# A change to a kernel

A Trainium2 kernel in raw Bass. Each change is traced through the code before it is run; then its result is given, and at the end why.

## The inputs

From the reference program:

~~~python
kernel_name = 'mk_flamingo_gated_d2_seqx_r4_841d1a'
~~~

The reference program's inputs, by name, type and shape:

~~~text
x: float32 [16, 256, 256]
ctx_1024: float32 [16, 77, 256]
g_xattn: float32 [2]
g_ffn: float32 [2]
L0_xattn_Wq: float32 [256, 256]
L0_xattn_bq: float32 [256]
L0_xattn_Wk: float32 [256, 16]
L0_xattn_bk: float32 [16]
L0_xattn_Wv: float32 [256, 16]
L0_xattn_bv: float32 [16]
L0_ffn_ln_gamma: float32 [256]
L0_ffn_ln_beta: float32 [256]
L0_ffn_mu: float32 [256, 16, 16]
L0_ffn_scale: float32 [1]
L0_ffn_w1: float32 [16, 256, 64]
L0_ffn_b1: float32 [16, 64]
L0_ffn_w2: float32 [16, 64, 256]
L0_ffn_b2: float32 [16, 256]
L1_xattn_w1: float32 [256, 1024]
L1_xattn_b1: float32 [1024]
L1_xattn_w2: float32 [1024, 256]
L1_xattn_b2: float32 [256]
L1_xattn_g1: float32 [256]
L1_xattn_beta1: float32 [256]
L1_xattn_g2: float32 [256]
L1_xattn_beta2: float32 [256]
L1_xattn_g3: float32 [256]
L1_xattn_beta3: float32 [256]
L1_ffn_gate_w: float32 [8, 256]
L1_ffn_W1: float32 [8, 384, 256]
L1_ffn_W2: float32 [8, 256, 192]
L1_ffn_Ws1: float32 [768, 256]
L1_ffn_Ws2: float32 [256, 384]
~~~

## The kernel

This version passes the check below. Parts that the changes do not touch are left out, as marked.

~~~python
from contextlib import ExitStack
import concourse.bass as bass
from concourse import mybir
F32 = mybir.dt.float32
F32R = mybir.dt.float32r
F16 = mybir.dt.float16
BF16 = mybir.dt.bfloat16
U32 = mybir.dt.uint32
ALU = mybir.AluOpType
ACT = mybir.ActivationFunctionType
AX = mybir.AxisListType
P = 128
NB, S, D = 16, 256, 256
TT = S // P
KD = D // P
L = 77
G, HD = 16, 16
UG = 8
# ... lines 19 to 22 left out
NE1, H1 = 8, 192
SH = 384
SC = SH // P
CW = 2 * D + D
XW = 2 * 2 * H1 + 2 * D
TB = 512
NBLK = NB * S // TB
BT = TB // P
NT = NB * S // P
TOKENS = NB * S
XT = 2 * NT + NE1 - 1
ROW = D + 2
ROWS = NE1 * TOKENS + 14 * P
# ... lines 36 to 39 left out
    def __init__(self, sem, per=1, step=1):
        self.sem, self.per, self.step = sem, per, step
def need(eng, sig, b, count=None):
# ... lines 43 to 46 left out
def reuse(eng, sig, b, count=None):
# ... lines 48 to 56 left out
    first = names.split()[0]
    return part.rearrange(f"p a {names} -> p (a {first}) {names[2:]}")
def reuse2(eng, sig, b, count=None):
# ... lines 60 to 82 left out
class Kernel:
# ... lines 84 to 86 left out
    def sb(self, ctx, name, shape, dt=F32):
        return ctx.enter_context(self.nc.sbuf_tensor(name, shape, dt))
    def ps(self, ctx, name, shape, dt=F32):
        return ctx.enter_context(self.nc.psum_tensor(name, shape, dt))
    def sig(self, ctx, name, per=1, step=1):
        sem = ctx.enter_context(self.nc.semaphore(name))
        self.used.append(sem.num)
        return Signal(sem, per, step)
# ... lines 95 to 105 left out
        self.sorted_rows = nc.dram_tensor("sorted_rows", [ROWS, ROW], F32, kind="Internal").ap()
        self.expert_out = nc.dram_tensor("expert_out", [2 * TOKENS, D], F32, kind="Internal").ap()
        with ExitStack() as whole:
            self.X = self.sb(whole, "x_all", [P, NB, TT, D])
            self.ident = self.sb(whole, "ident", [P, P])
            self.gates = self.sb(whole, "gates", [P, 4])
            self.minus_half = self.sb(whole, "minus_half", [P, 4])
# ... lines 113 to 142 left out
        first = 0 if e % 2 else SC * CW
# ... lines 144 to 146 left out
        X, CT, SL, ident = self.X, self.CT, self.SL, self.ident
        sb = lambda n, s, d=F32: self.sb(c, n, s, d)
        sig = lambda n, per=1, step=1: self.sig(c, n, per, step)
# ... lines 150 to 202 left out
        psA = self.ps(c, "ps_small_a", [P, 512])
        psS = self.ps(c, "ps_scores", [P, 2, 512])
        psT = self.ps(c, "ps_probT", [P, UG, P])
        psB = psT[:, UG // 2:UG, :].rearrange("p g q -> p (g q)")
        psR = self.ps(c, "ps_turned", [P, 512])
# ... lines 208 to 217 left out
        zt_mm, zt_ev, q_mm, q_ev = sig("zt_mm"), sig("zt_ev"), sig("q_mm"), sig("q_ev")
# ... lines 219 to 433 left out
            def combine(b):
                need(act, nm_done, b, 1)
                reuse(act, ct_mm, b)
                reuse(act, rec_done, b, 1)
                for t in range(TT):
                    ins_ = act.activation(comb[:, t, :], psL[:, t, :], ACT.Exp, bias=negmax[:, 0, t:t + 1],
                                          accum_out=esum[:, 0, t:t + 1])
                ins_.then_inc(ce_done.sem, 1)
# ... lines 442 to 489 left out
            def stats(b, src, bs, st, readers):
                reuse(dve, readers, b)
                alone(dve)
                for t in range(TT):
                    last = dve.bn_stats(bs[:, t, :], src[:, t, :])
                last.then_inc(st.sem, 1)
# ... lines 496 to 672 left out
            def logits(b):
                need(pe, xut_ev, b)
                reuse(pe, sl_ev, b)
                for t in range(TT):
                    for k in range(KD):
                        last = mm(psL[:, t, :], xuT[:, k, t * P:(t + 1) * P], mu_unit[:, k, :], k == 0, k == KD - 1)
                last.then_inc(lg_mm.sem, 1)
# ... lines 680 to 705 left out
        sb = lambda n, s, d=F32: self.sb(c, n, s, d)
        sig = lambda n, per=1, step=1: self.sig(c, n, per, step)
# ... lines 708 to 713 left out
        wst_in, wh_done, wl_done, rows_in = sig("wst_in", 1, 16), sig("wh_done"), sig("wl_done"), sig("rows_in", 1, 16)
# ... lines 715 to 768 left out
            def hidden(e):
                if e >= 2:
                    pe.wait_ge(h_ev.sem, e - 1)
                for k in range(KD):
                    last = pe.matmul(psH[e % 2][:, 0:NB * NS0], w1[:, k, e // 2, :], SL[:, k, :, e * NS0:(e + 1) * NS0],
                                     start=(k == 0), stop=(k == KD - 1))
                last.then_inc(h_mm.sem, 1)
# ... lines 776 to 788 left out
    def phase_c(self, c):
        nc, ins = self.nc, self.ins
        X, CT, SL, ident = self.X, self.CT, self.SL, self.ident
        sb = lambda n, s, d=F32: self.sb(c, n, s, d)
        sig = lambda n, per=1, step=1: self.sig(c, n, per, step)
        ISQ = float(D) ** -0.5
        YW = D + 2
        w1h, w1l, w2h, w2l, fb1, rows = self.f1h, self.f1l, self.f2h, self.f2l, self.fb1, self.rows
        cmask = sb("causal", [P, P])
        nmr = sb("minus_mean_rstd", [P, TT])
# ... lines 799 to 813 left out
        hf = sb("f_hidden", [P, 2, 2, S])
        hh, hl = sb("f_hidden_hi", [P, 2, 2, S], F32R), sb("f_hidden_lo", [P, 2, 2, S], F32R)
# ... lines 816 to 823 left out
        psT = self.ps(c, "c_turned", [P, 512])
# ... lines 825 to 840 left out
        h_mm, h_ev, hh_done, hl_done, f2_mm = sig("c_h_mm", 4), sig("c_h_ev", 4), sig("hh_done", 4), sig("hl_done", 4), sig("f2_mm", 4)
        r3_done, x3_done = sig("r3_done"), sig("x3_done")
        SELF, CROSS, MLP, LAST = range(4)
# ... lines 844 to 895 left out
            def rstd(name, b):
                l = lns[name]
                need(pool, l["mvd"], b)
                alone(pool)
                pool.tensor_scalar(l["rs"][:], l["mv"][:, :, 1], LN_EPS, None, ALU.add).then_inc(l["rss"].sem, 1)
                need(pool, l["rss"], b, 1)
                pool.tensor_tensor(l["rs"][:], l["rs"][:], self.minus_half[:, 0:TT], ALU.pow).then_inc(l["rss"].sem, 1)
# ... lines 903 to 915 left out
            def hidden_hi(b, q):
                need(pool, h_ev, b, q + 1)
                if q < 2:
                    reuse(pool, f2_mm, b, q + 3)
                else:
                    need(pool, f2_mm, b, q - 1)
                alone(pool)
                pool.tensor_copy(hh[:, q % 2], hf[:, q % 2]).then_inc(hh_done.sem, 1)
# ... lines 924 to 987 left out
            def stats(name, b, src):
                l = lns[name]
                reuse(dve, l["done"], b)
                alone(dve)
                for t in range(TT):
                    last = dve.bn_stats(l["bs"][:, t, :], src[:, t, :])
                last.then_inc(l["st"].sem, 1)
# ... lines 995 to 1000 left out
                last.then_inc(l["mvd"].sem, 1)
# ... lines 1002 to 1075 left out
            def hidden_lo(b, q):
                need(dve, hh_done, b, q + 1)
                dve.tensor_tensor(hl[:, q % 2], hf[:, q % 2], hh[:, q % 2].bitcast(F32), ALU.subtract).then_inc(hl_done.sem, 1)
# ... lines 1079 to 1125 left out
        def _(pe):
# ... lines 1127 to 1205 left out
            def mlp_out(b, q):
# ... lines 1207 to 1209 left out
                for j in range(2):
                    c_ = 2 * q + j
                    for t in range(TT):
                        cols = slice(t * P, (t + 1) * P)
# ... lines 1214 to 1219 left out
    def phase_d(self, c):
        nc, ins, ident = self.nc, self.ins, self.ident
        sb = lambda n, s, d=F32: self.sb(c, n, s, d)
        sig = lambda n, per=1, step=1: self.sig(c, n, per, step)
        X = self.X[:].rearrange("p (j a) t d -> p j (a t) d", j=NBLK)
        Y = self.out.rearrange("(j a) (t p) d -> p j (a t) d", p=P, j=NBLK)
        sorted_rows, expert_out = self.sorted_rows, self.expert_out
        early = self.early
        sh, sl = sb("s_weights_hi", [P, SC, CW], F32R), sb("s_weights_lo", [P, SC, CW], F32R)
        eh, el = sb("x_weights_hi", [P, NE1, XW], F32R), sb("x_weights_lo", [P, NE1, XW], F32R)
        router = sb("router", [P, KD, P])
        experts, token = sb("experts", [P, NE1]), sb("token", [P, NT])
        rung, tile_f = sb("rung", [P, NT]), sb("tile_f", [P, XT])
        base = sb("expert_base", [P, NE1])
        beforeb, onesb = sb("before", [P, P], BF16), sb("ones_b", [P, P], BF16)
        zn = sb("m_z", [P, 3, BT, ROW])
# ... lines 1236 to 1241 stand in the diff
        pick = sb("pick", [P, 2, BT, NE1])
        hits = sb("hits", [P, BT, NE1], BF16)
        place, picked = sb("place", [P, BT, NE1]), sb("place_picked", [P, 2, BT, NE1])
# ... lines 1245 to 1247 left out
        owner, gone = sb("tile_owner", [P, XT]), sb("tiles_gone", [P, XT])
        owner_i, row_f, row_i = sb("tile_expert", [P, XT], mybir.dt.int32), sb("tile_row_f", [P, XT]), sb("tile_row", [P, XT], mybir.dt.int32)
        aim, aim_i = sb("aim_f", [P, 6]), sb("aim", [P, 6], U32)
        tsum, gw = sb("top_sum", [P, NT]), sb("top_gated", [P, NT, 2])
        sg, hf = sb("silu", [P, 2, TB]), sb("m_hidden", [P, 2, TB])
        hh, hl = sb("m_hidden_hi", [P, 3, TB], F32R), sb("m_hidden_lo", [P, 3, TB], F32R)
        before, numbers = hf[:, 0, 0:P], hf[:, 1, :].bitcast(mybir.dt.int32)
        experts_i, token_i, rung_i, tile_i = (numbers[:, n * P:n * P + size] for n, size in enumerate((NE1, NT, NT, XT)))
# ... lines 1256 to 1262 stand in the diff
        xU = psG
        xH = psU
        xY = psA[:].rearrange("p (s a) d -> p s a d", s=2)
        xZ = (psT[:, 0:KD * P].rearrange("p (k q) -> p k q", q=P), psR[:, 0:KD, :])
        filled, made = sig("m_filled"), sig("m_made")
        gate_in, stage_in = sig("m_router_in", 1, 16), [sig(f"m_stage_in{j}", 1, 16) for j in range(2)]
        wsh_done, wsl_done, weh_done, wel_done = sig("m_wsh"), sig("m_wsl"), sig("m_weh"), sig("m_wel")
        st, mvd, rss, zn_done = sig("m_st"), sig("m_mvd"), sig("m_rss"), sig("m_zn")
        zt_mm, zf_ev, zh_done, zl_done, r_mm = sig("m_zt_mm"), sig("m_zf"), sig("m_zh"), sig("m_zl"), sig("m_r_mm")
        top_done, idx_done, pick_done, hits_done = sig("m_top"), sig("m_idx"), sig("m_pick"), sig("m_hits")
        tag_done, rank_mm, place_done, slot_done = sig("m_tag"), sig("m_rank_mm"), sig("m_place"), sig("m_slot")
        sent = [sig(f"m_sent{j}", 1, 16) for j in range(3)]
# ... lines 1275 to 1292 stand in the diff
            sp.wait_ge(filled.sem, 1)
            sp.dma_start(router[:, :, 0:NE1], ins["gate_wT"].rearrange("(k p) e -> p k e", p=P)).then_inc(gate_in.sem, 16)
            for e in range(1, NE1):
                if e == 1:
                    sp.wait_ge(wsl_done.sem, SC)
                else:
                    sp.wait_ge(wel_done.sem, e - 1)
                sp.dma_start(self.stage_expert(e), ins["expert_chunks"][:, e]).then_inc(stage_in[e % 2].sem, 16)
            for j in range(3):
                sp.wait_ge(sent[j].sem, 16 * 2 * BT * len(range(j, NBLK, 3)))
# ... lines 1303 to 1370 stand in the diff
                act.copy(sh[:, n, :], self.stage_shared(n)).then_inc(wsh_done.sem, 1)
            def expert_hi(e):
# ... lines 1373 to 1438 stand in the diff
                act.wait_ge(xt_mm.sem, i + 1)
                if i >= 2:
                    act.wait_ge(xu_mm.sem, i - 1)
                act.copy(zh[:, i % 2, :, 0:P], xZ[i % 2]).then_inc(xh_done.sem, 1)
# ... lines 1443 to 1447 left out
            def x_hi(i):
# ... lines 1449 to 1451 left out
                act.copy(hh[:, i % 3, 0:2 * P], xH[:, i % 2, 0:2 * P]).then_inc(xhh_done.sem, 1)
            def x_out(i):
                act.wait_ge(xd_mm.sem, i + 1)
                if i >= 3:
                    act.wait_ge(xo_out[i % 3].sem, 16 * (i // 3))
                act.copy(xo[:, i % 3, :], xY[:, i % 2, 0, :]).then_inc(xo_ev.sem, 1)
# ... lines 1458 to 1463 stand in the diff
                    x_zhi(i + 2)
                if i >= 2:
# ... lines 1466 to 1487 stand in the diff
                dve.wait_ge(wsh_done.sem, n + 1)
                dve.tensor_tensor(sl[:, n, :], self.stage_shared(n), sh[:, n, :].bitcast(F32), ALU.subtract).then_inc(wsl_done.sem, 1)
            def expert_lo(e):
                dve.wait_ge(weh_done.sem, e + 1)
                dve.tensor_tensor(el[:, e, :], self.stage_expert(e), eh[:, e, :].bitcast(F32), ALU.subtract).then_inc(wel_done.sem, 1)
            def stats(f):
                alone(dve)
                for t in range(BT):
                    last = dve.bn_stats(bs[:, f * BT + t, :], X[:, f, t, :])
                last.then_inc(st.sem, 1)
                dve.wait_ge(st.sem, f + 1)
                alone(dve)
                for t in range(BT):
                    last = dve.bn_aggr(mv[:, f * BT + t, :], bs[:, f * BT + t, :])
                last.then_inc(mvd.sem, 1)
            def top_two(f):
# ... lines 1504 to 1520 left out
                last.then_inc(pick_done.sem, 1)
                dve.wait_ge(pick_done.sem, f + 1)
# ... lines 1523 to 1530 stand in the diff
                dve.wait_ge(rank_mm.sem, f + 1)
                dve.tensor_tensor(place[:], ranks[:, 0:BT, :], spread(base[:].rearrange("p (a e) -> p a e", a=1), 1, BT), ALU.add)\
                   .then_inc(place_done.sem, 1)
                dve.wait_ge(place_done.sem, 4 * f + 1)
                dve.tensor_tensor(base[:], ranks[:, BT, :], base[:], ALU.add).then_inc(place_done.sem, 1)
# ... lines 1536 to 1538 left out
                dve.tensor_reduce(slot_f[:], picked[:], AX.X, ALU.add).then_inc(place_done.sem, 1)
                dve.wait_ge(place_done.sem, 4 * f + 4)
                if f >= 2:
# ... lines 1542 to 1562 stand in the diff
                                                    in1=X[:, b, part, :], op0=ALU.mult, op1=ALU.add)
                last.then_inc(res_done.sem, 1)
            def tile_table():
# ... lines 1566 to 1568 left out
                dve.tensor_tensor(tri[:], spread(experts[:].rearrange("p (e a) -> p e a", a=1), 2, NE1),
                                  spread(experts[:].rearrange("p (a e) -> p a e", a=1), 1, NE1), ALU.is_ge).then_inc(t_step.sem, 1)
# ... lines 1571 to 1597 left out
                dve.tensor_tensor(topd[:], top[:], spread(top[:, :, 0:1], 2, 8), ALU.subtract).then_inc(table.sem, 1)
# ... lines 1599 to 1603 left out
            dve.tensor_copy(token[:], token_i).then_inc(made.sem, 1)
            dve.wait_ge(made.sem, 1)
# ... lines 1606 to 1646 stand in the diff
                dve.tensor_scalar(aim_i[:, i % 6:i % 6 + 1], aim[:, i % 6:i % 6 + 1], 2.0, float(TOKENS), ALU.add, ALU.mult)\
                   .then_inc(aim_done.sem, 1)
            def x_zlo(i):
                dve.wait_ge(xh_done.sem, i + 1)
                dve.tensor_tensor(zl[:, i % 2, :, 0:P], xZ[i % 2], zh[:, i % 2, :, 0:P].bitcast(F32), ALU.subtract).then_inc(xl_done.sem, 1)
# ... lines 1652 to 1677 left out
            dve.tensor_reduce(tsum[:], topd[:], AX.X, ALU.add).then_inc(gate_w.sem, 1)
            dve.wait_ge(gate_w.sem, 1)
            dve.reciprocal(tsum[:], tsum[:]).then_inc(gate_w.sem, 1)
            dve.wait_ge(gate_w.sem, 2)
            dve.scalar_tensor_tensor(out=gw[:], in0=topd[:, :, 0:2], scalar=self.gates[:, 3:4],
# ... lines 1683 to 1716 stand in the diff
            pe.wait_ge(made.sem, 2)
            def turn_z(f, k):
                if k == 0:
                    pe.wait_ge(zn_done.sem, f + 1)
# ... lines 1721 to 1727 left out
            def logits(f):
                pe.wait_ge(zf_ev.sem, 2 * (f + 1))
                if f >= 1:
                    pe.wait_ge(idx_done.sem, 2 * f)
                for t in range(BT):
                    for k in range(KD):
                        last = pe.matmul(psR[:, t, :], zf[:, k, t * P:(t + 1) * P], router[:, k, :], start=(k == 0), stop=(k == KD - 1))
                last.then_inc(r_mm.sem, 1)
            def ranks(f):
# ... lines 1737 to 1740 left out
                pe.matmul(out(0, BT), beforeb[:], hits[:].rearrange("p t e -> p (t e)"), start=True, stop=False, skip_group_check=True)
                for t in range(BT):
# ... lines 1743 to 1807 stand in the diff
                out = xU[:, i % 2, 0:2 * H1]
                pick_w = lambda w, a, b_: w[:, bass.ds(e, 1), a:b_].rearrange("p a n -> p (a n)")
                for k in range(KD):
                    cols = (k * 2 * H1, (k + 1) * 2 * H1)
# ... lines 1812 to 1815 left out
            def x_hturn(i):
                pe.wait_ge(xm_done.sem, i + 1)
                if i >= 2:
                    pe.wait_ge(xhl_done.sem, i - 1)
# ... lines 1820 to 1826 stand in the diff
                out = xY[:, i % 2, 0, :]
                pick_w = lambda w, a, b_: w[:, bass.ds(e, 1), a:b_].rearrange("p a n -> p (a n)")
                whole, half = (XW - 2 * D, XW - D), (XW - D, XW)
                pe.matmul(out, hh[:, i % 3, 0:P], pick_w(eh, *whole), start=True, stop=False)
                pe.matmul(out, hl[:, i % 3, 0:P], pick_w(eh, *whole), start=False, stop=False)
# ... lines 1832 to 1842 stand in the diff
                    x_down(i - 2)
# ... lines 1844 to 1867 stand in the diff
    return ap.broadcast_to(shape)
def at2(tensor, b):
# ... lines 1870 to 1872 left out
def layout(inputs):
# ... lines 1874 to 1888 left out
    up = d.pop("L1_ffn_W1").transpose(2, 0, 1).reshape(KD, P, NE1, 2 * H1)
    down = d.pop("L1_ffn_W2").transpose(2, 0, 1)
# ... lines 1891 to 1894 left out
def kernel(**inputs):
# ... lines 1896 to 1899 left out
    ins = {name: nc.dram_tensor(name, a.shape, mybir.dt.from_np(a.dtype), kind="ExternalInput").ap()
# ... lines 1901 to 1904 left out
~~~

## The check

Each version is built for the chip and then run in the instruction-level simulator with its race detector on. The run must end, and the outputs must be finite and agree with the reference within bounds. A version can fail by a data race, a semaphore race, a deadlock, NaN or inf, wrong values, a read of memory that it has not written, or a refusal by the build. The simulator fills memory that was never written with NaN and refuses most reads of bytes that still belong to an earlier tile.

## Change 1, to the kernel above

~~~diff
--- before.py
+++ after.py
@@ -1236,6 +1236,7 @@
         zf = sb("m_zT", [P, KD, TB])
         zh, zl = sb("m_zT_hi", [P, 2, KD, TB], F32R), sb("m_zT_lo", [P, 2, KD, TB], F32R)
         bs, mv = sb("m_bs", [P, NT, 6]), sb("m_mv", [P, NT, 2])
+        halves = sb("minus_halves", [P, 2 * BT])
         rs, nmr = sb("m_rs", [P, NT]), sb("m_minus_mean_rstd", [P, NT])
         top, topd = sb("top", [P, NT, 8]), sb("top_under", [P, NT, 8])
         idx, idxf = sb("top_idx", [P, BT, 8], U32), sb("top_idx_f", [P, BT, 2])
@@ -1256,7 +1257,7 @@
         xo = early[:, 0:3 * D].rearrange("p (s d) -> p s d", d=D)
         past = early[:, 3 * D:3 * D + XT * NE1].rearrange("p (i e) -> p i e", e=NE1)
         rungs = early[:, 3 * D + XT * NE1:3 * D + (XT + NT) * NE1].rearrange("p (e n) -> p e n", n=NT)
-        back = early[:, 0:2 * 2 * BT * D].rearrange("p (s i t d) -> p s i t d", s=2, i=2, d=D)
+        back = early[:, 0:2 * 2 * BT * D].rearrange("p (s i n) -> p s i n", s=2, i=2)
         psG, psU = self.ps(c, "m_gate", [P, 2, TB]), self.ps(c, "m_up", [P, 2, TB])
         psA = self.ps(c, "m_acc", [P, BT, D])
         psT, psR = self.ps(c, "m_turned", [P, TB]), self.ps(c, "m_router", [P, BT, P])
@@ -1275,18 +1276,19 @@
         up_mm, silu_ev, mul_done, hh_done, hl_done, dn_mm, res_done = (sig(f"m_{n}") for n in ("up_mm", "silu", "mul", "hh", "hl", "dn_mm", "res"))
         t_step = sig("m_table_step")
         table, gate_exp, gate_w = sig("m_table"), sig("m_gate_exp"), sig("m_gate_w")
-        xz_in = [sig(f"x_z_in{j}", 1, 16) for j in range(3)]
+        xz_in = [sig(f"x_z_in{j}", 1, 16) for j in range(BT)]
         aim_f_done, aim_done = sig("x_aim_f"), sig("x_aim")
         xt_mm, xh_done, xl_done, xu_mm, xs_ev, xm_done = (sig(f"x_{n}") for n in ("zt_mm", "zh", "zl", "up_mm", "silu", "mul"))
         xht_mm, xhh_done, xhl_done, xd_mm, xo_ev = (sig(f"x_{n}") for n in ("ht_mm", "hh", "hl", "dn_mm", "out_ev"))
         xo_out = [sig(f"x_sent{j}", 1, 16) for j in range(3)]
-        back_in, sum_done, o_out = [sig(f"m_back_in{j}", 1, 16) for j in range(2)], sig("m_sum", 2), sig("m_o_out", 1, 16)
-        FIRST = [b for b in range(NBLK) if b % 2 == 0]
-        LAST = [b for b in range(NBLK) if b % 2 == 1]
-        def shared_at(b):
-            return b // 2 if b % 2 == 0 else len(FIRST) + b // 2
-        def bank_at(b, n):
-            return shared_at(b) * SC + n
+        back_in = [[sig(f"m_back_in{i}{j}", 1, 16) for j in range(2)] for i in range(2)]
+        sum_done, o_out = sig("m_sum", 2), sig("m_o_out", 1, 16)
+        FIRST, LAST = [0, 1, 3, 4, 6, 7], [2, 5]
+        TURN = FIRST + LAST
+        BESIDE = len(FIRST) * SC
+        def units(s):
+            return [u for u in range(2 * s - 1, 2 * s + 1) if u >= 0] if s < NBLK else list(range(2 * NBLK - 1, BESIDE))
+        kept = expert_out.rearrange("(i j p t) d -> p i j (t d)", i=2, j=NBLK, p=P)
         block = c.enter_context(nc.Block())
         @block.sync
         def _(sp):
@@ -1303,68 +1305,74 @@
             sp.wait_ge(table.sem, 3)
             for i in range(XT):
                 r = sp.value_load(row_i[0:1, i:i + 1], min_val=0, max_val=ROWS - P)
-                if i >= 3:
-                    sp.wait_ge(xt_mm.sem, i - 2)
-                    sp.wait_ge(aim_f_done.sem, i - 2)
-                sp.dma_start(zn[:, i % 3, 0, :], sorted_rows[bass.ds(r, P), :]).then_inc(xz_in[i % 3].sem, 16)
+                if i >= BT:
+                    sp.wait_ge(xt_mm.sem, i - BT + 1)
+                    sp.wait_ge(aim_f_done.sem, i - BT + 1)
+                sp.dma_start(zn[:, 0, i % BT, :], sorted_rows[bass.ds(r, P), :]).then_inc(xz_in[i % BT].sem, 16)
             sp.wait_ge(wel_done.sem, NE1)
             for j in range(3):
                 sp.wait_ge(xo_out[j].sem, 16 * len(range(j, XT, 3)))
-            rows = expert_out.rearrange("(i j t p) d -> p j i t d", i=2, j=NBLK, p=P)
-            for b in range(NBLK):
-                if b >= 2:
-                    sp.wait_ge(sum_done.sem, 2 * (b - 1))
-                for i in range(2):
-                    sp.dma_start(back[:, b % 2, i], rows[:, b, i]).then_inc(back_in[b % 2].sem, 16)
-                if b >= 1:
-                    sp.wait_ge(sum_done.sem, 2 * b)
-                    sp.dma_start(Y[:, b - 1], X[:, b - 1]).then_inc(o_out.sem, 16)
+            for c_, b in enumerate(TURN):
+                if c_ >= 2:
+                    sp.wait_ge(sum_done.sem, 2 * (c_ - 2) + 1)
+                sp.dma_start(back[:, c_ % 2, 0], kept[:, 0, b]).then_inc(back_in[0][c_ % 2].sem, 16)
+                if c_ >= 1:
+                    sp.wait_ge(sum_done.sem, 2 * c_)
+                    sp.dma_start(Y[:, TURN[c_ - 1]], X[:, TURN[c_ - 1]]).then_inc(o_out.sem, 16)
             sp.wait_ge(sum_done.sem, 2 * NBLK)
-            sp.dma_start(Y[:, NBLK - 1], X[:, NBLK - 1]).then_inc(o_out.sem, 16)
+            sp.dma_start(Y[:, TURN[-1]], X[:, TURN[-1]]).then_inc(o_out.sem, 16)
             sp.wait_ge(o_out.sem, 16 * NBLK)
         @block.gpsimd
         def _(pool):
             pool.memset(router[:], 0.0)
             pool.memset(onesb[:], 1.0)
+            pool.memset(halves[:], -0.5)
             pool.memset(before, 1.0)
             pool.iota(experts_i, pattern=[[1, NE1]], base=0, channel_multiplier=0)
-            pool.iota(token_i, pattern=[[P, NT]], base=-2 * TOKENS, channel_multiplier=1)
+            pool.iota(token_i, pattern=[[TB, NBLK], [1, BT]], base=-2 * TOKENS, channel_multiplier=BT)
             pool.iota(rung_i, pattern=[[P, NT]], base=0, channel_multiplier=0)
             pool.iota(tile_i, pattern=[[1, XT]], base=0, channel_multiplier=0).then_inc(filled.sem, 1)
             pool.wait_ge(filled.sem, 1)
             pool.affine_select(out=before, in_=before, compare_op=ALU.is_ge, fill=0.0, base=-1,
                                pattern=[[1, P]], channel_multiplier=-1).then_inc(filled.sem, 1)
-            def rstd(f):
-                cols = slice(f * BT, (f + 1) * BT)
-                pool.wait_ge(mvd.sem, f + 1)
+            def rstd(h):
+                cols = slice(2 * h * BT, 2 * (h + 1) * BT)
+                pool.wait_ge(mvd.sem, 2 * (h + 1))
                 alone(pool)
                 pool.tensor_scalar(rs[:, cols], mv[:, cols, 1], LN_EPS, None, ALU.add).then_inc(rss.sem, 1)
-                pool.wait_ge(rss.sem, 4 * f + 1)
-                pool.tensor_tensor(rs[:, cols], rs[:, cols], self.minus_half[:, 0:BT], ALU.pow).then_inc(rss.sem, 1)
-                pool.wait_ge(rss.sem, 4 * f + 2)
+                pool.wait_ge(rss.sem, 4 * h + 1)
+                pool.tensor_tensor(rs[:, cols], rs[:, cols], halves[:], ALU.pow).then_inc(rss.sem, 1)
+                pool.wait_ge(rss.sem, 4 * h + 2)
                 alone(pool)
                 pool.tensor_tensor(nmr[:, cols], mv[:, cols, 0], rs[:, cols], ALU.mult).then_inc(rss.sem, 1)
-                pool.wait_ge(rss.sem, 4 * f + 3)
+                pool.wait_ge(rss.sem, 4 * h + 3)
                 alone(pool)
                 pool.tensor_scalar(nmr[:, cols], nmr[:, cols], -1.0, None, ALU.mult).then_inc(rss.sem, 1)
             rstd(0)
             rstd(1)
             for s in range(NBLK):
-                if s + 2 < NBLK:
-                    rstd(s + 2)
                 pool.wait_ge(slot_done.sem, s + 1)
-                pool.wait_ge(tag_done.sem, 2 * (s + 1))
+                pool.wait_ge(tag_done.sem, s + 1)
                 for i in range(2):
                     for t in range(BT):
                         pool.indirect_dma_start(out=sorted_rows[:, :], in_=zn[:, s % 3, t, :], in_offset=None,
                                                 out_offset=bass.IndirectOffsetOnAxis(ap=slot_i[:, s % 2, i, t:t + 1], axis=0))\
                             .then_inc(sent[s % 3].sem, 16)
+                if s in (0, 2):
+                    rstd(s // 2 + 2)
             for i in range(XT):
                 pool.wait_ge(aim_done.sem, i + 1)
                 pool.wait_ge(xo_ev.sem, i + 1)
                 pool.indirect_dma_start(out=expert_out[:, :], in_=xo[:, i % 3, :], in_offset=None,
                                         out_offset=bass.IndirectOffsetOnAxis(ap=aim_i[:, i % 6:i % 6 + 1], axis=0),
                                         bounds_check=2 * TOKENS - 1, oob_is_err=False).then_inc(xo_out[i % 3].sem, 16)
+            for j in range(3):
+                pool.wait_ge(xo_out[j].sem, 16 * len(range(j, XT, 3)))
+            pool.wait_ge(wel_done.sem, NE1)
+            for c_, b in enumerate(TURN):
+                if c_ >= 2:
+                    pool.wait_ge(sum_done.sem, 2 * (c_ - 2) + 2)
+                pool.dma_start(back[:, c_ % 2, 1], kept[:, 1, b]).then_inc(back_in[1][c_ % 2].sem, 16)
         @block.scalar
         def _(act):
             def shared_hi(n):
@@ -1373,66 +1381,67 @@
                 if e >= 1:
                     act.wait_ge(stage_in[e % 2].sem, 16 * ((e + 1) // 2))
                 act.copy(eh[:, e, :], self.stage_expert(e)).then_inc(weh_done.sem, 1)
-            def apply(f, use):
-                act.wait_ge(rss.sem, 4 * (f + 1))
-                if use >= 3:
-                    act.wait_ge(sent[f % 3].sem, 16 * 2 * BT * (f // 3))
+            def apply(f, slot):
+                act.wait_ge(rss.sem, 4 * (f // 2 + 1))
                 for t in range(BT):
                     n = f * BT + t
-                    last = act.activation(zn[:, use % 3, t, 0:D], X[:, f, t, :], ACT.Identity, bias=nmr[:, n:n + 1], scale=rs[:, n:n + 1])
-                last.then_inc(zn_done.sem, 1)
+                    last = act.activation(zn[:, slot, t, 0:D], X[:, f, t, :], ACT.Identity, bias=nmr[:, n:n + 1], scale=rs[:, n:n + 1])
+                return last
+            def rows_in(f):
+                if f >= 3:
+                    act.wait_ge(sent[f % 3].sem, 16 * 2 * BT * (f // 3))
+                act.copy(zn[:, f % 3, :, D:D + 1], token[:, f * BT:(f + 1) * BT].rearrange("p (t a) -> p t a", a=1))
+                apply(f, f % 3).then_inc(zn_done.sem, 1)
             def zf_out(f, k):
                 act.wait_ge(zt_mm.sem, 2 * f + k + 1)
                 if k == 0 and f >= 1:
                     act.wait_ge(r_mm.sem, f)
-                    act.wait_ge(zl_done.sem, (f + 1) // 2)
+                    act.wait_ge(zl_done.sem, len([b for b in FIRST if b < f]))
                 act.copy(zf[:, k, :], psT[:]).then_inc(zf_ev.sem, 1)
             def z_hi(b):
                 act.wait_ge(zf_ev.sem, 2 * (b + 1))
-                at_ = shared_at(b)
-                if at_ >= 2:
-                    act.wait_ge(up_mm.sem, (at_ - 1) * SC)
-                act.copy(zh[:, at_ % 2], zf[:]).then_inc(zh_done.sem, 1)
-            def silu(b, n):
-                m = bank_at(b, n)
+                j = FIRST.index(b)
+                if j >= 2:
+                    act.wait_ge(up_mm.sem, (j - 1) * SC)
+                act.copy(zh[:, j % 2], zf[:]).then_inc(zh_done.sem, 1)
+            def silu(m):
                 act.wait_ge(up_mm.sem, m + 1)
                 if m >= 2:
                     act.wait_ge(mul_done.sem, m - 1)
-                act.activation(sg[:, m % 2, :], psG[:, n % 2, :], ACT.Silu).then_inc(silu_ev.sem, 1)
-            def hidden_hi(b, n):
-                m = bank_at(b, n)
+                act.activation(sg[:, m % 2, :], psG[:, m % 2, :], ACT.Silu).then_inc(silu_ev.sem, 1)
+            def hidden_hi(m):
                 act.wait_ge(mul_done.sem, m + 1)
                 if m >= 3:
                     act.wait_ge(dn_mm.sem, m - 2)
-                act.copy(hh[:, n, :], hf[:, m % 2, :]).then_inc(hh_done.sem, 1)
+                act.copy(hh[:, m % 3, :], hf[:, m % 2, :]).then_inc(hh_done.sem, 1)
+            act.wait_ge(made.sem, 2)
+            rows_in(0)
+            rows_in(1)
             for n in range(SC):
                 shared_hi(n)
-            apply(0, 0)
-            apply(1, 1)
             zf_out(0, 0)
             zf_out(0, 1)
             z_hi(0)
             expert_hi(0)
             for s in range(NBLK + 1):
-                b = (s - 1) // 2 * 2
+                first, *others = units(s)
                 if s + 1 < NBLK:
                     zf_out(s + 1, 0)
-                if s >= 1:
-                    silu(b, 0 if s % 2 else 2)
+                silu(first)
                 if s + 1 < NBLK:
                     zf_out(s + 1, 1)
-                    if s % 2:
+                    if s + 1 in FIRST:
                         z_hi(s + 1)
-                if s >= 1:
-                    hidden_hi(b, 0 if s % 2 else 2)
-                if s % 2:
-                    silu(b, 1)
+                hidden_hi(first)
+                for m in others:
+                    silu(m)
+                    hidden_hi(m)
                 if s + 2 < NBLK:
-                    apply(s + 2, s + 2)
-                if s % 2:
-                    hidden_hi(b, 1)
-                if 1 <= s + 1 < NE1:
+                    rows_in(s + 2)
+                if s + 1 < NE1:
                     expert_hi(s + 1)
+            act.wait_ge(sent[2].sem, 16 * 2 * BT * 2)
+            apply(LAST[0], 2).then_inc(zn_done.sem, 1)
             act.wait_ge(table.sem, 3)
             act.activation(topd[:], topd[:], ACT.Exp).then_inc(gate_exp.sem, 1)
             def x_zhi(i):
@@ -1458,6 +1467,9 @@
             x_zhi(0)
             x_zhi(1)
             for i in range(XT + 2):
+                if i == BT:
+                    act.wait_ge(sent[1].sem, 16 * 2 * BT * 3)
+                    apply(LAST[1], 1).then_inc(zn_done.sem, 1)
                 if i < XT:
                     x_silu(i)
                 if i + 2 < XT:
@@ -1466,22 +1478,18 @@
                     x_out(i - 2)
                 if 1 <= i <= XT:
                     x_hi(i - 1)
-            def z_turned(b, k):
-                q = b // 2
+            def z_turned(q, k):
+                j = len(FIRST) + q
                 act.wait_ge(zt_mm.sem, 2 * NBLK + 2 * q + k + 1)
-                if k == 0:
-                    act.wait_ge(up_mm.sem, (shared_at(b) - 1) * SC)
-                act.copy(zh[:, shared_at(b) % 2, k, :], (psT[:], psR[:].rearrange("p t q -> p (t q)"))[k]).then_inc(zh_done.sem, 1)
-            apply(1, 0)
-            for b in LAST:
-                z_turned(b, 0)
-                z_turned(b, 1)
-                if b + 2 < NBLK:
-                    act.wait_ge(zt_mm.sem, 2 * NBLK + 2 * (b // 2) + 2)
-                    apply(b + 2, (b // 2 + 1) % 3)
-                for n in range(SC):
-                    silu(b, n)
-                    hidden_hi(b, n)
+                act.copy(zh[:, j % 2, k, :], (psT[:], psR[:].rearrange("p t q -> p (t q)"))[k]).then_inc(zh_done.sem, 1)
+            z_turned(0, 0)
+            z_turned(0, 1)
+            for m in range(BESIDE, NBLK * SC):
+                silu(m)
+                hidden_hi(m)
+                if m == BESIDE:
+                    z_turned(1, 0)
+                    z_turned(1, 1)
         @block.vector
         def _(dve):
             def shared_lo(n):
@@ -1523,8 +1531,6 @@
                 dve.tensor_tensor(hits[:], pick[:, 0], pick[:, 1], ALU.add).then_inc(hits_done.sem, 1)
                 if f >= 3:
                     dve.wait_ge(sent[f % 3].sem, 16 * 2 * BT * (f // 3))
-                dve.tensor_copy(zn[:, f % 3, :, D:D + 1], token[:, f * BT:(f + 1) * BT].rearrange("p (t a) -> p t a", a=1))\
-                   .then_inc(tag_done.sem, 1)
                 dve.tensor_copy(zn[:, f % 3, :, D + 1:D + 2], idxf[:, :, 0:1]).then_inc(tag_done.sem, 1)
             def places(f):
                 ranks = psT[:, 0:(BT + 1) * NE1].rearrange("p (t e) -> p t e", e=NE1)
@@ -1542,21 +1548,22 @@
                     dve.wait_ge(sent[(f - 2) % 3].sem, 16 * 2 * BT * ((f - 2) // 3 + 1))
                 dve.tensor_copy(slot_i[:, f % 2], slot_f[:]).then_inc(slot_done.sem, 1)
             def z_lo(b):
-                at_ = shared_at(b)
-                dve.wait_ge(zh_done.sem, at_ + 1)
-                dve.tensor_tensor(zl[:, at_ % 2], zf[:], zh[:, at_ % 2].bitcast(F32), ALU.subtract).then_inc(zl_done.sem, 1)
-            def hidden(b, n):
-                m = bank_at(b, n)
+                j = FIRST.index(b)
+                dve.wait_ge(zh_done.sem, j + 1)
+                dve.tensor_tensor(zl[:, j % 2], zf[:], zh[:, j % 2].bitcast(F32), ALU.subtract).then_inc(zl_done.sem, 1)
+            def hidden(m):
                 dve.wait_ge(silu_ev.sem, m + 1)
                 if m >= 2:
                     dve.wait_ge(hl_done.sem, m - 1)
-                dve.tensor_tensor(hf[:, m % 2, :], psU[:, n % 2, :], sg[:, m % 2, :], ALU.mult).then_inc(mul_done.sem, 1)
-            def hidden_lo(b, n):
-                m = bank_at(b, n)
+                dve.tensor_tensor(hf[:, m % 2, :], psU[:, m % 2, :], sg[:, m % 2, :], ALU.mult).then_inc(mul_done.sem, 1)
+            def hidden_lo(m):
                 dve.wait_ge(hh_done.sem, m + 1)
-                dve.tensor_tensor(hl[:, n, :], hf[:, m % 2, :], hh[:, n, :].bitcast(F32), ALU.subtract).then_inc(hl_done.sem, 1)
-            def result(b):
-                dve.wait_ge(dn_mm.sem, bank_at(b, SC))
+                dve.tensor_tensor(hl[:, m % 3, :], hf[:, m % 2, :], hh[:, m % 3, :].bitcast(F32), ALU.subtract).then_inc(hl_done.sem, 1)
+                if m % SC == 0 and m:
+                    result(m // SC - 1)
+            def result(j):
+                b = TURN[j]
+                dve.wait_ge(dn_mm.sem, (j + 1) * SC)
                 for h in range(2):
                     part = slice(2 * h, 2 * h + 2)
                     last = dve.scalar_tensor_tensor(out=X[:, b, part, :], in0=psA[:, part, :], scalar=self.gates[:, 3:4],
@@ -1606,41 +1613,39 @@
             dve.tensor_scalar(token[:], token[:], 1.0 / TOKENS, None, ALU.mult)
             dve.tensor_scalar(base[:], experts[:], float(TOKENS), None, ALU.mult).then_inc(made.sem, 1)
             dve.wait_ge(made.sem, 2)
-            stats(0)
-            stats(1)
+            for f in range(4):
+                stats(f)
             for n in range(SC):
                 shared_lo(n)
             z_lo(0)
             expert_lo(0)
             for s in range(NBLK + 1):
-                b = (s - 1) // 2 * 2
+                first, *others = units(s)
                 if s < NBLK:
                     top_two(s)
-                if s >= 1:
-                    hidden(b, 0 if s % 2 else 2)
-                if s + 2 < NBLK:
-                    stats(s + 2)
-                if s >= 1:
-                    hidden_lo(b, 0 if s % 2 else 2)
+                hidden(first)
+                hidden_lo(first)
                 if s < NBLK:
                     places(s)
-                if s % 2 and s + 1 < NBLK:
+                if s + 1 in FIRST:
                     z_lo(s + 1)
-                if s % 2:
-                    hidden(b, 1)
-                    hidden_lo(b, 1)
-                elif s >= 1:
-                    result(b)
+                if s in (0, 2):
+                    stats(s + 4)
+                    stats(s + 5)
+                if s == NBLK - 1:
+                    tile_table()
+                for m in others:
+                    hidden(m)
+                    hidden_lo(m)
                 if s + 1 < NE1:
                     expert_lo(s + 1)
-                if s == NBLK - 1:
-                    tile_table()
+            result(len(FIRST) - 1)
             def aims(i):
-                dve.wait_ge(xz_in[i % 3].sem, 16 * (i // 3 + 1))
+                dve.wait_ge(xz_in[i % BT].sem, 16 * (i // BT + 1))
                 if i >= 6:
                     dve.wait_ge(aim_done.sem, i - 5)
-                dve.scalar_tensor_tensor(out=aim[:, i % 6:i % 6 + 1], in0=zn[:, i % 3, 0, D + 1:D + 2], scalar=owner[:, i:i + 1],
-                                         in1=zn[:, i % 3, 0, D:D + 1], op0=ALU.not_equal, op1=ALU.add).then_inc(aim_f_done.sem, 1)
+                dve.scalar_tensor_tensor(out=aim[:, i % 6:i % 6 + 1], in0=zn[:, 0, i % BT, D + 1:D + 2], scalar=owner[:, i:i + 1],
+                                         in1=zn[:, 0, i % BT, D:D + 1], op0=ALU.not_equal, op1=ALU.add).then_inc(aim_f_done.sem, 1)
                 dve.wait_ge(aim_f_done.sem, i + 1)
                 if i >= 6:
                     dve.wait_ge(xo_out[i % 3].sem, 16 * (i // 3 - 1))
@@ -1683,34 +1688,33 @@
                                      in1=spread(tsum[:].rearrange("p (n a) -> p n a", a=1), 2, 2), op0=ALU.mult, op1=ALU.mult)\
                .then_inc(gate_w.sem, 1)
             dve.wait_ge(gate_w.sem, 3)
-            def z_lo_turned(b):
+            def z_lo_turned(q):
+                j = len(FIRST) + q
                 for k, turned in enumerate((psT[:], psR[:].rearrange("p t q -> p (t q)"))):
-                    dve.wait_ge(zh_done.sem, len(FIRST) + 2 * (b // 2) + k + 1)
-                    last = dve.tensor_tensor(zl[:, shared_at(b) % 2, k, :], turned, zh[:, shared_at(b) % 2, k, :].bitcast(F32), ALU.subtract)
+                    dve.wait_ge(zh_done.sem, len(FIRST) + 2 * q + k + 1)
+                    last = dve.tensor_tensor(zl[:, j % 2, k, :], turned, zh[:, j % 2, k, :].bitcast(F32), ALU.subtract)
                 last.then_inc(zl_done.sem, 1)
-            def combine(b):
-                dve.wait_ge(back_in[b % 2].sem, 16 * 2 * (b // 2 + 1))
-                if b % 2:
-                    dve.wait_ge(res_done.sem, shared_at(b) + 1)
+            def combine(c_):
+                b = TURN[c_]
                 for i in range(2):
+                    dve.wait_ge(back_in[i][c_ % 2].sem, 16 * (c_ // 2 + 1))
+                    if i == 1:
+                        dve.wait_ge(sum_done.sem, 2 * c_ + 1)
                     for t in range(BT):
                         n = b * BT + t
-                        last = dve.scalar_tensor_tensor(out=X[:, b, t, :], in0=back[:, b % 2, i, t, :], scalar=gw[:, n, i:i + 1],
+                        last = dve.scalar_tensor_tensor(out=X[:, b, t, :], in0=back[:, c_ % 2, i, t * D:(t + 1) * D], scalar=gw[:, n, i:i + 1],
                                                         in1=X[:, b, t, :], op0=ALU.mult, op1=ALU.add)
                     last.then_inc(sum_done.sem, 1)
-                    if i == 0:
-                        dve.wait_ge(sum_done.sem, 2 * b + 1)
-            for b in LAST:
-                z_lo_turned(b)
-                hidden(b, 0)
-                combine(b - 1)
-                hidden_lo(b, 0)
-                hidden(b, 1)
-                hidden_lo(b, 1)
-                hidden(b, 2)
-                hidden_lo(b, 2)
-                result(b)
-                combine(b)
+            z_lo_turned(0)
+            for m in range(BESIDE, NBLK * SC):
+                hidden(m)
+                hidden_lo(m)
+                if m == BESIDE:
+                    z_lo_turned(1)
+                combine(m - BESIDE)
+            result(NBLK - 1)
+            combine(NBLK - 2)
+            combine(NBLK - 1)
         @block.tensor
         def _(pe):
             pe.wait_ge(gate_in.sem, 16)
@@ -1743,65 +1747,69 @@
                     last = pe.matmul(out(t + 1, BT + 1), onesb[:],
                                      spread(hits[:, t:t + 1, :], 1, BT - t), start=False, stop=(t == BT - 1), skip_group_check=True)
                 last.then_inc(rank_mm.sem, 1)
-            def up(b, n):
-                at_, m = shared_at(b), bank_at(b, n)
+            def up(m):
+                j, n = m // SC, m % SC
                 pe.wait_ge(wsl_done.sem, n + 1)
-                pe.wait_ge(zl_done.sem, at_ + 1)
+                pe.wait_ge(zl_done.sem, j + 1)
                 if m >= 2:
-                    pe.wait_ge(mul_done.sem, m if n == 0 else m - 1)
+                    pe.wait_ge(mul_done.sem, m - 1)
                 for ps_, col in ((psG, D), (psU, 0)):
                     for k in range(KD):
                         cols = slice(col + k * P, col + (k + 1) * P)
-                        out = ps_[:, n % 2, :]
-                        pe.matmul(out, sh[:, n, cols], zh[:, at_ % 2, k, :], start=(k == 0), stop=False)
-                        pe.matmul(out, sh[:, n, cols], zl[:, at_ % 2, k, :], start=False, stop=False)
-                        last = pe.matmul(out, sl[:, n, cols], zh[:, at_ % 2, k, :], start=False, stop=(k == KD - 1))
+                        out = ps_[:, m % 2, :]
+                        pe.matmul(out, sh[:, n, cols], zh[:, j % 2, k, :], start=(k == 0), stop=False)
+                        pe.matmul(out, sh[:, n, cols], zl[:, j % 2, k, :], start=False, stop=False)
+                        last = pe.matmul(out, sl[:, n, cols], zh[:, j % 2, k, :], start=False, stop=(k == KD - 1))
                 last.then_inc(up_mm.sem, 1)
-            def down(b, n):
-                pe.wait_ge(hl_done.sem, bank_at(b, n) + 1)
-                if n == 0 and shared_at(b) >= 1:
-                    pe.wait_ge(res_done.sem, shared_at(b))
+            def down(m):
+                j, n = m // SC, m % SC
+                pe.wait_ge(hl_done.sem, m + 1)
+                if n == 0 and j >= 1:
+                    pe.wait_ge(res_done.sem, j)
                 for t in range(BT):
                     cols = slice(t * P, (t + 1) * P)
-                    pe.matmul(psA[:, t, :], hh[:, n, cols], sh[:, n, 2 * D:CW], start=(n == 0 and t % 2 == 0), stop=False, skip_group_check=True)
-                    pe.matmul(psA[:, t, :], hh[:, n, cols], sl[:, n, 2 * D:CW], start=False, stop=False, skip_group_check=True)
-                    last = pe.matmul(psA[:, t, :], hl[:, n, cols], sh[:, n, 2 * D:CW], start=False, stop=(n == SC - 1), skip_group_check=True)
+                    pe.matmul(psA[:, t, :], hh[:, m % 3, cols], sh[:, n, 2 * D:CW], start=(n == 0 and t % 2 == 0), stop=False, skip_group_check=True)
+                    pe.matmul(psA[:, t, :], hh[:, m % 3, cols], sl[:, n, 2 * D:CW], start=False, stop=False, skip_group_check=True)
+                    last = pe.matmul(psA[:, t, :], hl[:, m % 3, cols], sh[:, n, 2 * D:CW], start=False, stop=(n == SC - 1), skip_group_check=True)
                 last.then_inc(dn_mm.sem, 1)
             turn_z(0, 0)
             turn_z(0, 1)
             logits(0)
             for s in range(NBLK + 1):
-                b = (s - 1) // 2 * 2
+                first, *others = units(s)
                 if s + 1 < NBLK:
                     turn_z(s + 1, 0)
-                if s >= 1:
-                    up(b, 0 if s % 2 else 2)
+                up(first)
                 if s + 1 < NBLK:
                     turn_z(s + 1, 1)
+                if first:
+                    down(first - 1)
                 if s < NBLK:
                     ranks(s)
-                if s % 2:
-                    up(b, 1)
-                elif s >= 1:
-                    down(b, 0)
-                    down(b, 1)
-                if s + 1 < NBLK:
+                for m in others:
+                    up(m)
+                    if m == others[0] and s + 1 < NBLK:
+                        logits(s + 1)
+                    down(m - 1)
+                if not others:
                     logits(s + 1)
-                if s >= 1 and s % 2 == 0:
-                    down(b, 2)
+            down(BESIDE - 1)
             pe.wait_ge(table.sem, 3)
             pe.wait_ge(wel_done.sem, NE1)
             pe.wait_ge(res_done.sem, len(FIRST))
             pe.wait_ge(place_done.sem, 4 * NBLK)
             def x_turn(i):
-                pe.wait_ge(xz_in[i % 3].sem, 16 * (i // 3 + 1))
+                pe.wait_ge(xz_in[i % BT].sem, 16 * (i // BT + 1))
                 if i >= 2:
                     pe.wait_ge(xl_done.sem, i - 1)
                 for k in range(KD):
-                    last = pe.transpose(xZ[i % 2][:, k, :], zn[:, i % 3, 0, k * P:(k + 1) * P], ident[:])
+                    last = pe.transpose(xZ[i % 2][:, k, :], zn[:, 0, i % BT, k * P:(k + 1) * P], ident[:])
                 last.then_inc(xt_mm.sem, 1)
+            owners = {}
+            def x_owner(i):
+                owners[i] = pe.value_load(owner_i[0:1, i:i + 1], min_val=0, max_val=NE1 - 1)
             def x_up(i):
-                e = pe.value_load(owner_i[0:1, i:i + 1], min_val=0, max_val=NE1 - 1)
+                e = owners[i]
                 pe.wait_ge(xl_done.sem, i + 1)
                 if i >= 2:
                     pe.wait_ge(xm_done.sem, i - 1)
@@ -1820,7 +1828,7 @@
                 pe.transpose(xH[:, i % 2, 0:P], hf[:, i % 2, 0:P], ident[:])
                 pe.transpose(xH[:, i % 2, P:2 * P], hf[:, i % 2, P:2 * P], ident[:]).then_inc(xht_mm.sem, 1)
             def x_down(i):
-                e = pe.value_load(owner_i[0:1, i:i + 1], min_val=0, max_val=NE1 - 1)
+                e = owners[i]
                 pe.wait_ge(xhl_done.sem, i + 1)
                 if i >= 2:
                     pe.wait_ge(xo_ev.sem, i - 1)
@@ -1832,11 +1840,14 @@
                 pe.matmul(out, hh[:, i % 3, 0:P], pick_w(el, *whole), start=False, stop=False)
                 pe.matmul(out, hh[:, i % 3, P:2 * P], pick_w(eh, *half), start=False, stop=False)
                 pe.matmul(out, hh[:, i % 3, P:2 * P], pick_w(el, *half), start=False, stop=True).then_inc(xd_mm.sem, 1)
+            x_owner(0)
             x_turn(0)
             x_turn(1)
             for i in range(XT + 2):
                 if i < XT:
                     x_up(i)
+                if i + 1 < XT:
+                    x_owner(i + 1)
                 if i + 2 < XT:
                     x_turn(i + 2)
                 if i >= 2:
@@ -1844,24 +1855,23 @@
                 if 1 <= i <= XT:
                     x_hturn(i - 1)
             pe.wait_ge(xo_ev.sem, XT)
-            def turn_last(b, k):
-                q = b // 2
-                if k == 0:
-                    pe.wait_ge(zn_done.sem, NBLK + q + 1)
-                    if q:
-                        pe.wait_ge(zl_done.sem, shared_at(b))
-                for t in range(BT):
-                    out = psT[:, t * P:(t + 1) * P] if k == 0 else psR[:, t, :]
-                    last = pe.transpose(out, zn[:, q % 3, t, k * P:(k + 1) * P], ident[:])
-                last.then_inc(zt_mm.sem, 1)
-            for b in LAST:
-                turn_last(b, 0)
-                turn_last(b, 1)
-                for n in range(SC):
-                    up(b, n)
-                    if n >= 1:
-                        down(b, n - 1)
-                down(b, SC - 1)
+            def turn_last(q):
+                pe.wait_ge(zn_done.sem, NBLK + q + 1)
+                if q:
+                    pe.wait_ge(zl_done.sem, len(FIRST) + q)
+                for k in range(KD):
+                    for t in range(BT):
+                        out = psT[:, t * P:(t + 1) * P] if k == 0 else psR[:, t, :]
+                        last = pe.transpose(out, zn[:, 2 - q, t, k * P:(k + 1) * P], ident[:])
+                    last.then_inc(zt_mm.sem, 1)
+            turn_last(0)
+            for m in range(BESIDE, NBLK * SC):
+                up(m)
+                if m == BESIDE:
+                    turn_last(1)
+                else:
+                    down(m - 1)
+            down(NBLK * SC - 1)
 def spread(ap, dim, n):
     shape = list(ap.shape)
     shape[dim] = n
~~~

### Trace

**Step 1. Hunks in order.**
- Setup: new SBUF `halves` [P, 8]; `back` loses its (t, d) split; `xz_in` goes from 3 to 4 semaphores; `back_in` becomes 2 by 2; `FIRST` and `LAST` get new values; `TURN`, `BESIDE`, `units` and `kept` are new.
- SP: gathers go to `zn[:, 0, i % BT, :]`; the return loop follows `TURN` and loads half 0 only.
- Pool: `halves` memset, new `token_i` pattern, `rstd` per pair of blocks, `tag_done` waited at s + 1, half 1 of `back` loaded here.
- ACT: `rows_in` writes the token tag; `silu`, `hidden_hi` take m; the two `LAST` blocks are normalised before and during the expert loop.
- DVE: tag copy removed, `hidden`, `hidden_lo` take m, `result` takes j and is called inside `hidden_lo`; stats moved; `combine` follows `TURN`.
- PE: `up`, `down` by m, `up` on banks m % 2; `owners` keeps loaded registers; `turn_last(q)` reads `zn[:, 2 - q]`.

**Step 2. Indices.** BESIDE = 6 * 3 = 18. `units(0)` = [0], `units(1)` = [1, 2], `units(4)` = [7, 8], `units(7)` = [13, 14], `units(8)` = [15, 16, 17]. The loop covers 0..17 once, and the tail covers 18..23. Only s = 0 has no others, so `logits(s + 1)` is issued once for each s + 1 from 1 to 7.

**Step 3. Token rows.** The tag is f*512 + 4p + t - 8192, scaled by 1/4096. Adding 2 and multiplying by 4096 gives f*512 + 4p + t, plus 4096 for the second choice. `kept` splits rows as (i j p t), with t = 4, so row i*4096 + j*512 + 4p + t lands at partition p, columns t*D. `combine` reads `t * D:(t + 1) * D`. These agree. The pattern has 8*4 = 32 elements, the size of `token_i`.

**Step 4. Tag bytes and their order.** Does ACT read `token` after it is written? `act.wait_ge(made.sem, 2)` follows the increment on `base`, which comes after the scaling of `token` on the same FIFO queue. Is the tag written before the scatter? The copy precedes the activation that raises `zn_done`; from there `turn_z`, `zf_ev`, `r_mm`, `hits_done`, `rank_mm` and `slot_done` lead to Pool. For f >= 3 `rows_in` waits for `sent[f % 3]` first. The slot is ordered both ways.

**Step 5. rstd.** `rss` counts 4 per pair. `rows_in(4)` at ACT s = 2 needs 12, from `rstd(2)` after Pool's s = 0, whose `mvd` 6 comes from DVE's stats(4), stats(5) at s = 0. `rows_in(6)` at s = 4 needs 16, from `rstd(3)` after Pool's s = 2; stats(6), stats(7) run at DVE s = 2. `halves` is 8 wide, as `cols` is, and its memset precedes the Pool wait on `filled`. No cycle here.

**Step 6. Shared part, first trips.** At s = 0 PE runs turn_z(1,0), up(0), turn_z(1,1), ranks(0), logits(1). ACT runs zf_out(1,0), silu(0), zf_out(1,1), z_hi(1), hidden_hi(0). DVE runs top_two(0), hidden(0), hidden_lo(0), places(0), z_lo(1). Each wait is fed by an earlier item. At s = 3, units are 5 and 6: z_hi(4) has j = 3 and waits `up_mm` 6, met by up(5), which PE issues before turn_z(4,1). z_hi(7), with j = 5, waits `up_mm` 12 at s = 6, met by up(11). Left-out waits in `ranks` and `turn_z` cannot be checked.

**Step 7. PSUM banks in the loop.** up(m) writes `psG[:, m % 2]`, `psU[:, m % 2]` after `mul_done` m - 1, that is after hidden(m - 2), the last reader, with silu(m - 2) ahead of it. That closes bank reuse.

**Step 8. Gathers.** Trip i = 4 waits `xt_mm` 1 and `aim_f_done` 1, so slot 0 of four has been read by both. Trip 70 waits 67 and reuses trip 66's slot. `sent[0]` is fully awaited before the first gather. ACT writes the `LAST` rows into slots 2 and 1 after `sent[2]` 256 and `sent[1]` 384, counts that match blocks 2, 5 and 1, 4, 7. No overlap.

**Step 9. Registers.** `owners` holds 71 loaded values, at most four of them in use at once. The earlier code made 142 loads on PE. How the builder frees registers is not printed, so a small doubt stays.

**Step 10. Results, counted by call.** `hidden_lo(m)` ends with `if m % SC == 0 and m:` then `result(m // SC - 1)`. In the main loop m = 3, 6, 9, 12, 15 give result(0) to result(4). After it stands `result(len(FIRST) - 1)`, which is result(5); `res_done` is 6, what PE awaits before the expert loop. In the tail m = 18 satisfies the same test: 18 % 3 = 0, so hidden_lo(18) calls result(5) again. m = 21 calls result(6), and `result(NBLK - 1)` closes with result(7). So result(5) runs twice, nine calls for eight blocks.

**Step 11. What the second result(5) touches.** Its wait is `dn_mm` >= 18, met long before, so it does not block. It reads all of `psA` and adds it, times the gate, to `X[:, 7]`. By then `psA` has been overwritten through `xY` by the expert loop. These are finite leftovers; block 7's output is wrong, since combine(5) comes later at m = 23 and only adds.

**Step 12. Is that read ordered against PE?** down(18) waits `hl_done` 19 and, with n = 0 and j = 6, `res_done` 6. The increment of `hl_done` to 19 sits on the subtraction in hidden_lo(18), issued before result(5). `res_done` is already 6 from the first result(5). Nothing else holds down(18): up(18), turn_last(1), up(19) precede it on PE, and none waits for the second result(5). So PE writes `psA[:, 0..3, :]` while DVE may still read the same banks. The PSUM page of the Trainium skill names a TensorE write with a VectorE read of one bank and quadrant as a collision.

**Step 13. The count stays one ahead.** The duplicate makes `res_done` 7. down(21) waits `res_done` 7, meant for result(6), but that value is already there after the duplicate. hidden_lo(21) raises `hl_done` to 22 before result(6) reads `psA`, so down(21), with `start` on its first matmul, is also unordered with that read. A second race of the same kind.

**Step 14. Return path.** Half 0 for c_ >= 2 waits `sum_done` 2(c_ - 2) + 1 and half 1 waits 2(c_ - 2) + 2; each half has its own semaphore by c_ % 2, and `combine` waits for each in turn. Y for `TURN[c_ - 1]` waits `sum_done` 2c_. `xo_out` totals are awaited on SP and Pool alike. For blocks 2 and 5, combine(6) and combine(7) follow result(6) and result(7). This part stands.

**Step 15. Weighing.** The second result(5) occurs on every schedule. It has two consequences: an unordered PE write and DVE read of `psA` at down(18), again at down(21), and wrong values in block 7. The detector meets the unordered accesses during the run, before outputs are compared. The register doubt of step 9 is only possible. The forecast is a data race on `psA`, with wrong values behind it.

Verdict before the run: it fails with a data race (chance of passing: 3 in 100).

### Result

The version failed with a data race.

~~~text
PsumBankConflict: PSUM bank conflict (core 0): PE WRITE(m_acc) and the earlier DVE READ(m_acc) both use PSUM bank 4, partitions 0-31, and nothing orders them: the earlier instruction is DVE instruction #2204 and engine PE is only synchronized with DVE instructions through #2203.
Prior Instruction I-9132 : DVE TensorScalarPtr wait:S[m_dn_mm]>=18 out=[dt.float32@x_all_set+7168:[[8192, 128], [1, 512]]] in=[dt.float32@m_acc_set:[[1024, 128], [1, 512]], dt.float32@gates_set+3:[[4, 128], [1, 1]], dt.float32@x_all_set+7168:[[8192, 128], [1, 512]]] op0=AluOpType.mult reverse0=False op1=AluOpType.add reverse1=False apply_transpose=False is_tensor_scalar_addr=False is_scalar_tensor_tensor=True is_tensor_tensor_scan=False negate_second_output=False 
Current Instruction I-14587 :  PE Matmult wait:S[m_res]>=6 out=[dt.float32@m_acc_set:[[1024, 128], [1, 256]]] in=[dt.float32r@s_weights_hi_set+512:[[2304, 128], [1, 256]], dt.float32r@m_hidden_hi_set:[[1536, 128], [1, 128]]] start_tensor_calc=True stop_tensor_calc=False tile_size=(128, 128) tile_position=(0, 0) 
~~~

## Trying a fix

Steps 10 and 12 found this fault. DVE #2204 (I-9132, `m_dn_mm` >= 18, `x_all` +7168) is the repeated result(5) on block 7; PE I-14587, waiting only for `m_res` >= 6, is down(18). The cure skips m = BESIDE in `hidden_lo`; PE's expert loop needs the explicit call.

~~~diff
--- before.py
+++ after.py
@@ -1560,5 +1560,5 @@
                 dve.wait_ge(hh_done.sem, m + 1)
                 dve.tensor_tensor(hl[:, m % 3, :], hf[:, m % 2, :], hh[:, m % 3, :].bitcast(F32), ALU.subtract).then_inc(hl_done.sem, 1)
-                if m % SC == 0 and m:
+                if m % SC == 0 and m not in (0, BESIDE):
                     result(m // SC - 1)
             def result(j):
~~~

The calls become result(0) to result(4), the explicit result(5), then result(6) at m = 21 and result(7): eight. `res_done` 6 now covers every `result` read before down(18), and 7 comes from result(6) before down(21). That wait for `dn_mm` 21 is met by down(20), so no deadlock follows. Later code was unchecked by the stopped run: `combine(7)` reads X after result(7) with only the `sum_done` 13 wait between, which should order it. Wrong token rows remain a small risk. Chance of passing: 88 in 100.

The patched version passed the check.

The run confirms that without the extra call every access to `psA` is ordered and the outputs agree; the patched version was not run on a chip. The patch cures the fault and gives up nothing of the change. The message prints only the wait for `m_res` on I-14587; `down(18)` as a whole also waits for `hl_done` 19. "only the `sum_done` 13 wait between" is false: `back_in` waits stand there as well.

## Why change 1 failed

The deciding rule, that TensorE and VectorE may not access one PSUM bank and quadrant at once, is on the PSUM page of the Trainium skill. Before the change, `result(b)` was called explicitly once per block, so each `res_done` count stood for one finished block.

A chip would be harmed: the duplicate adds stale `psA` to block 7 on every run, and the page says a collision corrupts reads.

The trace in hindsight. The forecast was right. Steps 10 and 12 decided it, and they hold. One detail of step 11 is false: `x_down` writes only `xY[:, i % 2, 0, :]`, which is `psA[:, 0, :]` and `psA[:, 2, :]`, so the other two parts of `psA` still held block 7's own sum; block 7 comes out wrong all the same. The wrong values of step 11 and the second race of step 13, at `down(21)`, were not seen, since the run stopped at the first race; the patched version has neither, since both come from the duplicate call. The register doubt of step 9 is settled for build and simulator: the patched version keeps `owners` and passes. Step 6 left open the waits inside `ranks` and `turn_z`, whose lines are left out; that pass shows no deadlock there in the simulator.

To carry over. When a per-block call moves into a helper that fires on a loop index, and an explicit call covers one boundary, count the calls over every loop that uses the helper; an extra increment lets a later wait pass early.
